# A change to a kernel

A Trainium2 kernel in raw Bass. Each change is traced through the code before it is run; then its result is given, and at the end why.

## The inputs

From the reference program:

~~~python
kernel_name = 'mk_decoder_preln_d4_seqx_r8_b6c9bd'
~~~

The reference program's inputs, by name, type and shape:

~~~text
x: float32 [16, 64, 256]
ctx_512: float32 [16, 64, 64]
L0_attn_Wq: float32 [192, 256]
L0_attn_Wk: float32 [192, 256]
L0_attn_Wv: float32 [384, 256]
L0_attn_Wb: float32 [6, 256]
L0_attn_Wa: float32 [6, 256]
L0_attn_A_log: float32 [6]
L0_attn_dt_bias: float32 [6]
L0_attn_conv_wq: float32 [192, 4]
L0_attn_conv_wk: float32 [192, 4]
L0_attn_conv_wv: float32 [384, 4]
L0_attn_Wg: float32 [384, 256]
L0_attn_norm_w: float32 [64]
L0_attn_Wo: float32 [256, 384]
L0_ffn_gate_w: float32 [256, 8]
L0_ffn_fc1_w: float32 [8, 256, 256]
L0_ffn_fc1_b: float32 [8, 256]
L0_ffn_fc2_w: float32 [8, 256, 256]
L0_ffn_fc2_b: float32 [8, 256]
L0_ffn_alpha: float32 [8]
L1_attn_Wa: float32 [64, 256]
L1_attn_ba: float32 [64]
L1_attn_Wb: float32 [64, 256]
L1_attn_bb: float32 [64]
L1_attn_Wout: float32 [256, 64]
L1_attn_bout: float32 [256]
L1_xattn_Wq: float32 [2048, 256]
L1_xattn_w_kc_q: float32 [16, 128, 192]
L1_xattn_w_kc_kv: float32 [16, 128, 64]
L1_xattn_W_qr: float32 [16, 192, 64]
L1_xattn_W_kr: float32 [16, 64, 64]
L1_xattn_Wo: float32 [256, 2048]
L1_ffn_Wg: float32 [8, 256, 256]
L1_ffn_Wu: float32 [8, 256, 256]
L1_ffn_Wd: float32 [8, 256, 256]
L1_ffn_Ga: float32 [2, 256, 64]
L1_ffn_Gb: float32 [2, 64, 256]
L1_ffn_Ua: float32 [2, 256, 64]
L1_ffn_Ub: float32 [2, 64, 256]
L1_ffn_Da: float32 [2, 256, 64]
L1_ffn_Db: float32 [2, 64, 256]
L1_ffn_Wr: float32 [256, 8]
L1_ffn_temperature: float32 [1]
L2_attn_Wq: float32 [16, 256, 16]
L2_attn_bq: float32 [16, 16]
L2_attn_Wk: float32 [16, 256, 16]
L2_attn_bk: float32 [16, 16]
L2_attn_Wv: float32 [16, 256, 16]
L2_attn_bv: float32 [16, 16]
L2_attn_Wo: float32 [256, 256]
L2_attn_bo: float32 [256]
L2_xattn_Wq: float32 [2048, 256]
L2_xattn_w_kc_q: float32 [16, 128, 192]
L2_xattn_w_kc_kv: float32 [16, 128, 64]
L2_xattn_W_qr: float32 [16, 192, 64]
L2_xattn_W_kr: float32 [16, 64, 64]
L2_xattn_Wo: float32 [256, 2048]
L2_ffn_weight: float32 [256, 256]
L2_ffn_scale: float32 [256]
L2_ffn_expert_masks: float32 [32, 256, 256]
L2_ffn_router_w: float32 [32, 256]
L3_attn_Wq_a: float32 [256, 192]
L3_attn_q_norm_w: float32 [192]
L3_attn_Wq_b: float32 [192, 3072]
L3_attn_Wk_rope: float32 [256, 64]
L3_attn_Wkv_a: float32 [256, 64]
L3_attn_kv_norm_w: float32 [64]
L3_attn_Wkv_b: float32 [64, 4096]
L3_attn_Wo: float32 [2048, 256]
L3_ffn_A: float32 [8, 64, 256]
L3_ffn_Bw: float32 [8, 256, 64]
L3_ffn_Wg: float32 [8, 256]
~~~

## The kernel

This version passes the check below. Parts that the changes do not touch are left out, as marked.

~~~python
from contextlib import ExitStack, contextmanager
import concourse.bass as bass
from concourse import mybir
P = 128
BATCH, SEQ, D = 16, 64, 256
TOK = BATCH * SEQ
NT = TOK // P
KC = D // P
BANK = 512
EPS_LN = 1e-5
ALU = mybir.AluOpType
ACT = mybir.ActivationFunctionType
# ... lines 13 to 19 left out
STAGES = list(range(11))
# ... lines 21 to 42 left out
class Kit:
    @contextmanager
    def stage(self, *names):
# ... lines 46 to 50 left out
        self.former = list(named.values())
# ... lines 52 to 65 left out
def bc(ap, dim, n):
    lst = [list(p) for p in ap.ap]
# ... lines 68 to 93 left out
    nc, x, h, hT, ps = k.nc, k.x, k.h, k.hT, k.ps
# ... lines 95 to 192 left out
def row_on_all(ap, n=P):
    return bass.AP(tensor=ap.tensor, offset=ap.offset, ap=[[0, n]] + [list(p) for p in ap.ap])
# ... lines 195 to 211 left out
    nc, ps, x = k.nc, k.ps, k.x
# ... lines 213 to 439 left out
    nc, ps, x = k.nc, k.ps, k.x
# ... lines 441 to 608 left out
    nc, ps = k.nc, k.ps
# ... lines 610 to 694 left out
def stage_L1_both(k, w):
    nc, ps = k.nc, k.ps
# ... lines 697 to 709 left out
    with k.stage("proj", "tanh", "cut", "scan", "out", "hb", "xh", "xs", "vzero", "vals", "c1", "c1s", "c2", "c2s", "nf", "nfs",
# ... lines 711 to 802 left out
        def _(act):
# ... lines 804 to 819 left out
            for g, dst in enumerate((a, b)):
# ... lines 821 to 922 left out
def stage_L2_xattn(k, w):
    nc, ps = k.nc, k.ps
# ... lines 925 to 939 left out
    swapped = bass.AP(tensor=swapped.tensor, offset=swapped.offset + BANK,
                      ap=[list(swapped.ap[0]), [-BANK, 2]] + [list(e) for e in swapped.ap[2:]])
# ... lines 942 to 1025 left out
    nc, ps = k.nc, k.ps
# ... lines 1027 to 1186 left out
        attend(k, block, s, t, lambda h: (0, P), lambda h: qb[:, h % 3, :],
               {"pe": lambda pe, h: pe_q(pe, 2 * h), "pe_b": lambda pe, h: pe_q(pe, 2 * h + 1),
                "act": lambda act, h: act_q(act, 2 * h), "act_b": lambda act, h: act_q(act, 2 * h + 1),
                "dve": lambda dve, h: dve_q(dve, 2 * h), "dve_b": lambda dve, h: dve_q(dve, 2 * h + 1), "ready": lambda h: 2 * h + 2}, 192 ** -0.5, causal=k.causal, turned=False)
class First:
    def __init__(self, room, E):
        self.mx, self.eq, self.mr = room.take(NT), room.take(NT, E), room.take(NT)
def pick_first(k, chain, vals, f, sel, picked=None):
    nc = k.nc
    E = vals.shape[-1]
    chain.step(nc.vector.tensor_reduce(f.mx, vals, AX.X, ALU.max))
    chain.step(nc.vector.tensor_tensor(f.eq, vals, bc(f.mx, 2, E), ALU.is_equal))
    chain.step(nc.vector.tensor_tensor(f.eq, f.eq, bc(k.rev[:, 0:E], 1, NT), ALU.mult))
    chain.step(nc.vector.tensor_reduce(f.mr, f.eq, AX.X, ALU.max))
    if picked is None:
        chain.step(nc.vector.tensor_tensor(sel, f.eq, bc(f.mr, 2, E), ALU.is_equal))
    else:
        nc.vector.tensor_tensor(sel, f.eq, bc(f.mr, 2, E), ALU.is_equal).then_inc(picked, 1)
def softmax_rows(k, dve, chain, s, logits, pr, mx, sm):
    nc = k.nc
    E = pr.shape[-1]
    chain.step(nc.vector.tensor_reduce(mx, logits, AX.X, ALU.max))
    nc.vector.tensor_tensor(pr, logits, bc(mx, 2, E), ALU.subtract).then_inc(s["shifted"], 1)
    dve.wait_ge(s["exps"], 1)
    chain.step(nc.vector.tensor_reduce(sm, pr, AX.X, ALU.add))
    chain.step(nc.vector.reciprocal(sm, sm))
    chain.step(nc.vector.tensor_tensor(pr, pr, bc(sm, 2, E), ALU.mult))
def route_logits(k, pe, w_router, E, bank, sem):
    for j in range(NT):
        for c in range(KC):
            last = k.nc.tensor.matmul(k.ps[:, bank, j * E:(j + 1) * E], k.hT[:, c, j * P:(j + 1) * P],
                                      w_router[:, c, :], start=c == 0, stop=c == KC - 1)
    last.then_inc(sem, 1)
def load_L0_ffn(k, w, sem):
    d, eng, r = k.dram, k.nc.sync, w.region
    w.fc1, w.fc2 = r.take(8, KC, D), r.take(8, KC, D)
    w.gate, w.b1, w.b2, w.alpha = r.take(KC, 8), r.take(2, 8), r.take(D, rows=8), r.take(8)
    p = "L0_ffn_"
    eng.dma_start(w.gate, d[p + "gate_w"].rearrange("(c p) e -> p c e", p=P)).then_inc(sem, 16)
    eng.dma_start(w.b1, d[p + "fc1_b"]).then_inc(sem, 16)
    eng.dma_start(w.b2, d[p + "fc2_b"]).then_inc(sem, 16)
    eng.dma_start(w.alpha, row_on_all(d[p + "alpha"])).then_inc(sem, 16)
    for e in range(8):
        eng.dma_start(w.fc1[:, e], d[p + "fc1_w"][e].rearrange("(c p) i -> p c i", p=P)).then_inc(sem, 16)
        eng.dma_start(w.fc2[:, e], d[p + "fc2_w"][e].rearrange("(c p) i -> p c i", p=P)).then_inc(sem, 16)
    return 16 * 20
def stage_L0_ffn(k, w):
    nc, ps, x, E = k.nc, k.ps, k.x, 8
    k.work.clear()
    r = k.work
    pr, sel, sel2, rest, comb = (r.take(NT, E) for _ in range(5))
    f = First(r, E)
    mx, sm = r.take(NT), r.take(NT)
    act1 = r.take(2, KC, TOK)
    combT = r.take(TOK, rows=E)
    h_top, h_rest = k.rounded.take(KC, TOK, dt=F32R), k.rounded.take(KC, TOK, dt=F32R)
    w_top, w_rest = k.rounded.take(2, KC, P, dt=F32R), k.rounded.take(2, KC, P, dt=F32R)
    half_weights = lambda q: w.fc1[:, q // 2, :, (q % 2) * P:(q % 2 + 1) * P]
    with k.stage("h_top", "h_rest", "w_top", "w_rest", "logits", "shifted", "exps", "chain", "comb", "combT", "cT", "h1", "gelu", "y", "acc", "bias", "biased",
                 *NORM_SEMS) as (block, s):
        def accumulate_bank(i):
            return ps[:, 4 + i, :].rearrange("p (a d) -> p a d", a=2)
        @block.tensor
        def _(pe):
            pe.wait_ge(w.sem, w.loaded)
            route_logits(k, pe, w.gate, E, 7, s["logits"])
            for e in range(E + 1):
                if e < E:
                    for m in range(2):
                        q = 2 * e + m
                        pe.wait_ge(s["w_rest"], q + 1)
                        if e == 0:
                            pe.wait_ge(s["h_rest"], KC)
                        for half in range(2):
                            n = 4 * e + 2 * m + half
                            if e:
                                pe.wait_ge(s["gelu"], n - 3)
                            for c in range(KC):
                                for part, (a, b) in enumerate(((w_top, h_top), (w_top, h_rest), (w_rest, h_top))):
                                    last = nc.tensor.matmul(ps[:, 2 * m + half, :], a[:, q % 2, c, :],
# ... lines 1267 to 1273 stand in the diff
                    last.then_inc(s["combT"], 1)
                    pe.wait_ge(s["cT"], 1)
                    for i in range(4):
                        for jj in range(2):
                            j = 2 * i + jj
                            last = nc.tensor.matmul(ps[:, 4 + i, jj * D:(jj + 1) * D], combT[:, j * P:(j + 1) * P], w.b2,
                                                    start=True, stop=True)
                        last.then_inc(s["bias"], 1)
                if e >= 1:
                    pe.wait_ge(s["gelu"], 4 * e)
                    for i in range(4):
                        if e >= 2:
                            pe.wait_ge(s["acc"], 8 * (e - 2) + 2 * i + 2)
                        else:
                            pe.wait_ge(s["biased"], i + 1)
                        for jj in range(2):
                            j = 2 * i + jj
                            for c in range(KC):
                                last = nc.tensor.matmul(ps[:, 4 + i, jj * D:(jj + 1) * D], act1[:, (e - 1) % 2, c, j * P:(j + 1) * P],
                                                        w.fc2[:, e - 1, c, :], start=c == 0, stop=c == KC - 1)
                        last.then_inc(s["y"], 1)
            for i in range(NT // 2):
                norm_turn(k, s, pe, i, (0, 1))
        @block.gpsimd
        def _(pool):
            for q in range(2 * E):
                pool.wait_ge(s["w_top"], q + 1)
                nc.gpsimd.tensor_tensor(w_rest[:, q % 2], half_weights(q), w_top[:, q % 2], ALU.subtract).then_inc(s["w_rest"], 1)
        def round_weights(act, q):
            nc.scalar.copy(w_top[:, q % 2], half_weights(q)).then_inc(s["w_top"], 1)
        @block.scalar
        def _(act):
            for c in range(KC):
                nc.scalar.copy(h_top[:, c, :], k.hT[:, c, :]).then_inc(s["h_top"], 1)
            act.wait_ge(w.sem, w.loaded)
            round_weights(act, 0)
            round_weights(act, 1)
            act.wait_ge(s["shifted"], 1)
            nc.scalar.activation(pr, pr, ACT.Exp).then_inc(s["exps"], 1)
            for e in range(E):
                if e >= 2:
                    act.wait_ge(s["y"], 4 * (e - 1))
                for m in range(2):
                    for half in range(2):
                        act.wait_ge(s["h1"], 4 * e + 2 * m + half + 1)
                        nc.scalar.activation(act1[:, e % 2, m, half * BANK:(half + 1) * BANK], ps[:, 2 * m + half, :], ACT.Gelu,
                                             bias=w.b1[:, m, e:e + 1]).then_inc(s["gelu"], 1)
                    if e + 1 < E:
                        round_weights(act, 2 * e + m + 2)
            norm_scalar_part(k, s, act, (0, 1))
        @block.vector
        def _(dve):
            chain = Chain(dve, s["chain"])
            for c in range(KC):
                dve.wait_ge(s["h_top"], c + 1)
                nc.vector.tensor_tensor(h_rest[:, c, :], k.hT[:, c, :], h_top[:, c, :], ALU.subtract).then_inc(s["h_rest"], 1)
            dve.wait_ge(w.sem, w.loaded)
            dve.wait_ge(s["logits"], 1)
            softmax_rows(k, dve, chain, s, ps[:, 7, 0:NT * E].rearrange("p (j e) -> p j e", e=E), pr, mx, sm)
            pick_first(k, chain, pr, f, sel)
            chain.step(nc.vector.scalar_tensor_tensor(rest, sel, -2.0, pr, ALU.mult, ALU.add))
            pick_first(k, chain, rest, f, sel2)
            chain.step(nc.vector.tensor_tensor(sel, sel, sel2, ALU.add))
            chain.step(nc.vector.tensor_tensor(pr, pr, sel, ALU.mult))
            chain.step(nc.vector.tensor_reduce(sm, pr, AX.X, ALU.add))
            chain.step(nc.vector.reciprocal(sm, sm))
            chain.step(nc.vector.tensor_tensor(pr, pr, bc(sm, 2, E), ALU.mult))
            nc.vector.tensor_tensor(comb, pr, bc(w.alpha, 1, NT), ALU.mult).then_inc(s["comb"], 1)
            dve.wait_ge(s["combT"], 1)
            nc.vector.tensor_copy(combT, ps[0:E, 5:7, :].rearrange("p a b -> p (a b)")).then_inc(s["cT"], 1)
            for i in range(4):
                dve.wait_ge(s["bias"], i + 1)
                nc.vector.tensor_tensor(x[:, 2 * i:2 * i + 2, :], x[:, 2 * i:2 * i + 2, :], accumulate_bank(i), ALU.add).then_inc(s["biased"], 1)
            dve.wait_ge(s["biased"], 4)
            for e in range(E):
                for j in range(NT):
                    if j % 2 == 0:
                        dve.wait_ge(s["y"], 4 * e + j // 2 + 1)
                    if e:
                        dve.wait_ge(s["acc"], 8 * (e - 1) + j + 1)
                    nc.vector.scalar_tensor_tensor(x[:, j, :], accumulate_bank(j // 2)[:, j % 2, :], comb[:, j, e:e + 1], x[:, j, :],
                                                   ALU.mult, ALU.add).then_inc(s["acc"], 1)
                    if e == E - 1 and j % 2:
                        dve.wait_ge(s["acc"], 8 * e + j + 1)
                        norm_front(k, s, dve, j // 2)
                        if j > 1:
                            norm_back(k, s, dve, j // 2 - 1)
            norm_back(k, s, dve, NT // 2 - 1)
def load_L1_ffn(k, w, sem):
    d, eng, r = k.dram, k.nc.sync, w.region
    w.g, w.u, w.d = r.take(8, KC, D), r.take(8, KC, D), r.take(8, KC, D)
    w.low = [(r.take(2, D, rows=64), r.take(2, D, rows=64)) for _ in range(3)]
    w.router, w.temp = r.take(KC, 8), r.take(1)
    p = "L1_ffn_"
    eng.dma_start(w.router, d[p + "Wr"].rearrange("(c p) e -> p c e", p=P)).then_inc(sem, 16)
    eng.dma_start(w.temp, row_on_all(d[p + "temperature"])).then_inc(sem, 16)
    for (a, b), n in zip(w.low, "GUD"):
        eng.dma_start(a, d[p + n + "aT"].rearrange("e r d -> r e d")).then_inc(sem, 16)
        eng.dma_start(b, d[p + n + "b"].rearrange("e r d -> r e d")).then_inc(sem, 16)
    for e in range(8):
        for t, n in ((w.g, "Wg"), (w.u, "Wu"), (w.d, "Wd")):
            eng.dma_start(t[:, e], d[p + n][e].rearrange("(c p) i -> p c i", p=P)).then_inc(sem, 16)
    return 16 * (8 + 24)
def stage_L1_ffn(k, w):
    import math
    nc, ps, x, E = k.nc, k.ps, k.x, 8
    CENTER, LOWER, UPPER = 1.0 / math.e, 0.5 - math.log(4.0 / 3.0), 0.5
    k.work.clear()
    r = k.work
    z, dist, fb, sel, sel2, zone, wt = (r.take(NT, E) for _ in range(7))
    f = First(r, E)
    sm, sm2, ne = r.take(NT), r.take(NT), r.take(NT)
    mid = r.take(2, KC, TOK)
# ... lines 1387 to 1393 stand in the diff
            return [(t, e, c, ab) for t, ab in zip((w.g, w.u, w.d), w.low) for e in range(2) for c in range(KC)]
        @block.tensor
# ... lines 1396 to 1406 stand in the diff
                    for m in range(2):
                        q = 2 * e + m
                        pe.wait_ge(s["w_rest"], 2 * q + 2)
                        for half in range(2):
                            n = 4 * e + 2 * m + half
                            if n >= 2:
                                pe.wait_ge(s["mid"], n - 1)
                            for i in range(2):
                                for c in range(KC):
                                    for part, (a, b) in enumerate(((w_top, h_top), (w_top, h_rest), (w_rest, h_top))):
                                        last = nc.tensor.matmul(ps[:, 2 * (n % 2) + i, :], a[:, q % 2, i, c, :],
# ... lines 1418 to 1423 stand in the diff
                        if e >= 2:
                            pe.wait_ge(s["acc"], 8 * (e - 2) + 2 * i + 2)
                        for jj in range(2):
# ... lines 1427 to 1433 stand in the diff
        @block.gpsimd
        def _(pool):
            for q in range(2 * E):
                pool.wait_ge(s["w_top"], 2 * q + 2)
# ... lines 1438 to 1443 stand in the diff
        def _(act):
# ... lines 1445 to 1451 stand in the diff
            act.wait_ge(s["dist"], 1)
            nc.scalar.activation(wt, dist, ACT.Exp, scale=-1.0 / 0.1).then_inc(s["expd"], 1)
            nc.scalar.activation(fb, dist, ACT.Exp, scale=-1.0 / 0.3).then_inc(s["expd"], 1)
            for n in range(4 * E):
                act.wait_ge(s["gu"], n + 1)
                if n >= 2:
                    act.wait_ge(s["mid"], n - 1)
                nc.scalar.activation(sil[:, n % 2, :], ps[:, 2 * (n % 2), :], ACT.Silu).then_inc(s["silu"], 1)
                if n % 2 == 0 and n // 2 + 1 < 2 * E:
                    round_weights(act, n // 2 + 1)
            norm_scalar_part(k, s, act, (0, 1))
        @block.vector
        def _(dve):
            chain = Chain(dve, s["chain"])
            for c in range(KC):
                dve.wait_ge(s["h_top"], c + 1)
                nc.vector.tensor_tensor(h_rest[:, c, :], k.hT[:, c, :], h_top[:, c, :], ALU.subtract).then_inc(s["h_rest"], 1)
            dve.wait_ge(w.sem, w.loaded)
# ... lines 1470 to 1479 stand in the diff
            chain.step(nc.vector.tensor_scalar(dist, z, CENTER, None, ALU.subtract))
            nc.vector.scalar_tensor_tensor(dist, dist, -1.0, dist, ALU.mult, ALU.max).then_inc(s["dist"], 1)
            dve.wait_ge(s["expd"], 2)
            chain.step(nc.vector.tensor_tensor(wt, wt, zone, ALU.mult))
            chain.step(nc.vector.tensor_reduce(sm, wt, AX.X, ALU.add))
            chain.step(nc.vector.tensor_scalar(ne, sm, 1e-8, None, ALU.is_lt))
            pick_first(k, chain, fb, f, sel)
            chain.step(nc.vector.scalar_tensor_tensor(zone, sel, -2.0, fb, ALU.mult, ALU.add))
            pick_first(k, chain, zone, f, sel2)
            chain.step(nc.vector.tensor_tensor(sel, sel, sel2, ALU.add))
            chain.step(nc.vector.tensor_tensor(fb, fb, sel, ALU.mult))
            chain.step(nc.vector.tensor_reduce(sm2, fb, AX.X, ALU.add))
            chain.step(nc.vector.tensor_scalar(sm2, sm2, 1e-8, None, ALU.max))
            chain.step(nc.vector.reciprocal(sm2, sm2))
            chain.step(nc.vector.tensor_tensor(sm2, sm2, ne, ALU.mult))
            chain.step(nc.vector.tensor_tensor(fb, fb, bc(sm2, 2, E), ALU.mult))
            chain.step(nc.vector.tensor_scalar(ne, ne, -1.0, 1.0, ALU.mult, ALU.add))
            chain.step(nc.vector.tensor_tensor(wt, wt, bc(ne, 2, E), ALU.mult))
            chain.step(nc.vector.tensor_tensor(wt, wt, fb, ALU.add))
            chain.step(nc.vector.tensor_reduce(sm, wt, AX.X, ALU.add))
# ... lines 1500 to 1505 stand in the diff
                    dve.wait_ge(s["silu"], n + 1)
                    if i == 0 and e >= 2:
                        dve.wait_ge(s["y"], 4 * (e - 1))
                    nc.vector.tensor_tensor(mid[:, e % 2, i // 2, (i % 2) * BANK:(i % 2 + 1) * BANK], sil[:, n % 2, :],
                                            ps[:, 2 * (n % 2) + 1, :], ALU.mult).then_inc(s["mid"], 1)
            def accumulate(e):
                for j in range(NT):
                    if j % 2 == 0:
# ... lines 1514 to 1520 stand in the diff
                        norm_front(k, s, dve, j // 2)
                        if j > 1:
                            norm_back(k, s, dve, j // 2 - 1)
            for e in range(E):
                products(e)
                if e:
                    accumulate(e - 1)
            accumulate(E - 1)
            norm_back(k, s, dve, NT // 2 - 1)
def load_L2_ffn(k, w, sem):
    d, eng, r = k.dram, k.nc.sync, w.region
    w.mask = r.take(32, KC, D)
    w.wT, w.router, w.scale = k.fixed.take(KC, D), k.fixed.take(KC, 32), k.fixed.take(D)
    p = "L2_ffn_"
    eng.dma_start(w.wT, d[p + "weightT"].rearrange("(c p) o -> p c o", p=P)).then_inc(sem, 16)
    eng.dma_start(w.router, d[p + "routerT"].rearrange("(c p) e -> p c e", p=P)).then_inc(sem, 16)
    eng.dma_start(w.scale, row_on_all(d[p + "scale"])).then_inc(sem, 16)
    for e in range(32):
        eng.dma_start(w.mask[:, e], d[p + "masksT"][e].rearrange("(c p) o -> p c o", p=P)).then_inc(sem, 16)
    return 16 * 35
BLOCKS = (TOK - 32) // P + 32
def stage_L2_ffn(k, w):
    nc, ps, x, h, E = k.nc, k.ps, k.x, k.h, 32
    MAGIC = 1.5 * 2 ** 23
    GROUP, LOADS, STORES, TURNED, WEIGHTS = 3, 4, 3, 3, 4
    groups = BLOCKS // GROUP
    assert groups * GROUP == BLOCKS
    k.work.clear()
    r = k.work
    pr, sel = r.take(NT, E), r.take(NT, E, dt=BF16)
    f = First(r, E)
    mx, sm = r.take(NT), r.take(NT)
    before, every = r.take(P, dt=BF16), r.take(P, dt=BF16)
    step, number = r.take(NT), r.take(BLOCKS)
    above, place = r.take(E, NT), r.take(NT, E)
    count, nblk, ends, base, one = (r.take(E) for _ in range(5))
    spot = r.take(NT, dt=U32)
    past, passed = r.take(BLOCKS, E), r.take(BLOCKS)
    table = r.take(BLOCKS, dt=I32)
    slots, sortedT = r.take(LOADS, GROUP, D), r.take(TURNED, KC, P)
    ys, weight = r.take(STORES, GROUP, D), r.take(WEIGHTS, KC, D)
    back = slots.rearrange("p a n d -> p (a n) d")[:, 0:NT, :]
    flat = w.mask.rearrange("p e c o -> p (e c o)")
    by_group = lambda t: t.rearrange("(g n p) d -> g p n d", n=GROUP, p=P)
    sorted_in, sorted_out = by_group(k.sorted_in), by_group(k.sorted_out)
    with k.stage("logits", "shifted", "exps", "chain", "ternary", "masked", "order", "sel", "ranks", "spots", "table",
                 "sent", "slots0", "slots1", "slots2", "slots3", "sorted", "sortedT", "y", "ys", "kept0", "kept1", "kept2",
                 *(f"back{j}" for j in range(NT)), "added", *NORM_SEMS) as (block, s):
        loaded = lambda g: (s[f"slots{g % LOADS}"], 16 * (g // LOADS + 1))
        kept = lambda g: (s[f"kept{g % STORES}"], 16 * (g // STORES + 1))
        @block.tensor
        def _(pe):
            def turn(b):
                g, n = divmod(b, GROUP)
                if n == 0:
                    pe.wait_ge(*loaded(g))
                if b >= 4:
                    pe.wait_ge(s["sortedT"], b - 3)
                for c in range(KC):
                    last = nc.tensor.transpose(ps[:, b % 4, c * P:(c + 1) * P], slots[:, g % LOADS, n, c * P:(c + 1) * P], k.ident)
                last.then_inc(s["sorted"], 1)
            def apply(b):
                pe.wait_ge(s["sortedT"], b + 1)
                pe.wait_ge(s["masked"], b + 1)
                if b >= 4:
                    pe.wait_ge(s["ys"], b - 3)
                for c in range(KC):
                    last = nc.tensor.matmul(ps[:, 4 + b % 4, 0:D], sortedT[:, b % TURNED, c, :], weight[:, b % WEIGHTS, c, :],
                                            start=c == 0, stop=c == KC - 1)
                last.then_inc(s["y"], 1)
            pe.wait_ge(w.sem, w.loaded)
            route_logits(k, pe, w.router, E, 7, s["logits"])
            pe.wait_ge(s["order"], 3)
            pe.wait_ge(s["sel"], 1)
            nc.tensor.matmul(ps[:, 5, 0:NT * E], every, sel.rearrange("p j e -> p (j e)"), start=True, stop=True)
            nc.tensor.matmul(ps[:, 6, 0:NT * E], before, sel.rearrange("p j e -> p (j e)"), start=True, stop=False)
            for j in range(NT - 1):
                last = nc.tensor.matmul(ps[:, 6, (j + 1) * E:NT * E].rearrange("p (j e) -> p j e", e=E), every,
                                        bc(sel[:, j, :], 1, NT - 1 - j), start=False, stop=j == NT - 2)
            last.then_inc(s["ranks"], 1)
            turn(0)
            turn(1)
            for b in range(BLOCKS):
                if b + 2 < BLOCKS:
                    turn(b + 2)
                apply(b)
            for i in range(NT // 2):
                norm_turn(k, s, pe, i, (0, 1))
        @block.scalar
# ... lines 1610 to 1721 left out
def stage_L3_ffn(k, w):
    nc, ps, x, E, R = k.nc, k.ps, k.x, 8, 64
# ... lines 1724 to 1729 left out
    low, lowT = r.take(2, BANK), r.take(2, BANK)
    with k.stage("logits", "shifted", "exps", "chain", "low", "kept", "turned", "copied", "y", "added") as (block, s):
        @block.tensor
        def _(pe):
            pe.wait_ge(w.sem, w.loaded)
            route_logits(k, pe, w.router, E, 7, s["logits"])
            for i in range(NT + 2):
                if i < NT:
# ... lines 1738 to 1741 left out
                    last.then_inc(s["low"], 1)
                if 1 <= i <= NT:
# ... lines 1744 to 1747 left out
                    for q in range(4):
                        last = nc.tensor.transpose(ps[:, 2 + j % 2, q * P:(q + 1) * P], low[:, j % 2, q * P:(q + 1) * P], k.ident)
# ... lines 1750 to 1768 left out
        def _(dve):
# ... lines 1770 to 1775 left out
            for j in range(NT + 2):
                if j < NT:
                    dve.wait_ge(s["low"], j + 1)
                    if j >= 2:
                        dve.wait_ge(s["turned"], j - 1)
                    nc.vector.tensor_tensor(low[:, j % 2, :].rearrange("p (e r) -> p e r", r=R),
# ... lines 1782 to 1797 left out
def stage_L2_attn(k, w):
    nc, ps, x = k.nc, k.ps, k.x
# ... lines 1800 to 1807 left out
    with k.stage("bk", "qk", "copied", "xb") as (block, s):
        @block.tensor
        def _(pe):
            pe.wait_ge(w.sem, w.loaded)
            for i, t in enumerate((w.q, w.k)):
# ... lines 1813 to 2008 left out
def stage_L0_attn(k, w):
    nc, ps, x = k.nc, k.ps, k.x
# ... lines 2011 to 2163 left out
    with k.stage(*names) as (block, s):
# ... lines 2165 to 2173 left out
        def _(pe):
            def decays(h):
# ... lines 2176 to 2178 left out
                for half, own in enumerate(halves):
# ... lines 2180 to 2182 left out
            def products(h, q, bank):
                n, rows = h // 3, slice(32 * (h % 3), 32 * (h % 3) + 32)
                for j in range(NT):
                    for half, own in enumerate(halves):
# ... lines 2187 to 2197 left out
            def turn(h):
                pe.wait_ge(s["R1"], h + 1)
                for j in range(NT):
                    for half, own in enumerate(halves):
# ... lines 2202 to 2204 left out
            def first(h, l):
# ... lines 2206 to 2211 left out
                for j in range(NT):
                    for half, own in enumerate(halves):
# ... lines 2214 to 2216 left out
            def second(h, l):
# ... lines 2218 to 2222 left out
                if l < 5:
                    for j in range(NT):
                        for half, own in enumerate(halves):
                            nc.tensor.matmul(ps[own, 3 * (h % 2) + 1, j * SEQ:(j + 1) * SEQ], Rm[h % 4][own, j, :],
                                             Wm[h % 2][own, j, :], start=True, stop=True, tile_position=(SEQ * half, SEQ * half))
                for j in range(NT):
                    for half, own in enumerate(halves):
# ... lines 2230 to 2232 left out
            def solve(h):
                pe.wait_ge(s["R"], nth(h, 5, 5))
                for j in range(NT):
                    for half, own in enumerate(halves):
# ... lines 2237 to 2240 left out
            def outputs(h):
                pe.wait_ge(s["Us"], h + 1)
                for j in range(NT):
                    for half, own in enumerate(halves):
# ... lines 2245 to 2487 left out
def decoder(nc, dram, out):
    with ExitStack() as ctx:
# ... lines 2490 to 2495 left out
        k.ps = ctx.enter_context(nc.psum_tensor("ps", [P, 8, BANK], F32))
# ... lines 2497 to 2519 left out
        for n, layer in enumerate(STAGES):
# ... lines 2521 to 2627 left out
~~~

## The check

Each version is built for the chip and then run in the instruction-level simulator with its race detector on. The run must end, and the outputs must be finite and agree with the reference within bounds. A version can fail by a data race, a semaphore race, a deadlock, NaN or inf, wrong values, a read of memory that it has not written, or a refusal by the build. The simulator fills memory that was never written with NaN and refuses most reads of bytes that still belong to an earlier tile. The race detector takes semaphore waits and drains, with what follows from them, as order. Queue order serves between TensorE's matmuls and transposes, except in the row-tile case below; on another engine it does not order a compute instruction's write after an earlier compute instruction's read, whatever the distance. It also counts as data races, when nothing orders them, two engines on one PSUM bank and 32-partition quadrant, reads included; two matmuls from different row tiles of one tiling mode into one bank and quadrant; and two Pool instructions in which different Q7 cores both read or both write the same 16 partitions, the cores being counted from each operand's start partition. A wait on an engine's compute instruction covers its earlier compute instructions. Most reads of SBUF or PSUM bytes last written under another tensor's name are refused, padding included.

## Change 1, to the kernel above

~~~diff
--- before.py
+++ after.py
@@ -1267,7 +1267,7 @@
                                                             b[:, c, half * BANK:(half + 1) * BANK],
                                                             start=c == 0 and part == 0, stop=c == KC - 1 and part == 2)
                             last.then_inc(s["h1"], 1)
-                if e == 0:
+                if e == 1:
                     pe.wait_ge(s["comb"], 1)
                     for j in range(NT):
                         last = nc.tensor.transpose(ps[0:E, 5 + j // 4, (j % 4) * P:(j % 4 + 1) * P], comb[:, j, :], k.ident)
@@ -1387,7 +1387,8 @@
     sil = r.take(2, BANK)
     h_top, h_rest = k.rounded.take(KC, TOK, dt=F32R), k.rounded.take(KC, TOK, dt=F32R)
     w_top, w_rest = k.rounded.take(2, 2, KC, P, dt=F32R), k.rounded.take(2, 2, KC, P, dt=F32R)
-    half_weights = lambda q: [t[:, q // 2, :, (q % 2) * P:(q % 2 + 1) * P] for t in (w.g, w.u)]
+    TURN = (2, 3, 4, 5, 6, 7, 0, 1)
+    half_weights = lambda q: [t[:, TURN[q // 2], :, (q % 2) * P:(q % 2 + 1) * P] for t in (w.g, w.u)]
     with k.stage("h_top", "h_rest", "w_top", "w_rest", "low", "lowed", "logits", "z", "sig", "dist", "expd", "chain", "gu", "silu", "mid", "y", "acc",
                  *NORM_SEMS) as (block, s):
         def low_targets():
@@ -1396,11 +1397,12 @@
         def _(pe):
             pe.wait_ge(w.sem, w.loaded)
             route_logits(k, pe, w.router, E, 7, s["logits"])
-            for n, (_, e, c, (a, b)) in enumerate(low_targets()):
-                last = nc.tensor.matmul(ps[:, n // 2, (n % 2) * D:(n % 2 + 1) * D], a[:, e, c * P:(c + 1) * P], b[:, e, :],
-                                        start=True, stop=True)
-            last.then_inc(s["low"], 1)
-            pe.wait_ge(s["lowed"], 6)
+            def low_rank(part):
+                for n, (_, e, c, (a, b)) in list(enumerate(low_targets()))[6 * part:6 * part + 6]:
+                    last = nc.tensor.matmul(ps[:, 4 + n // 2 % 3, (n % 2) * D:(n % 2 + 1) * D], a[:, e, c * P:(c + 1) * P], b[:, e, :],
+                                            start=True, stop=True)
+                last.then_inc(s["low"], 1)
+            low_rank(0)
             pe.wait_ge(s["h_rest"], KC)
             for e in range(E + 1):
                 if e < E:
@@ -1418,6 +1420,11 @@
                                                                 b[:, c, half * BANK:(half + 1) * BANK],
                                                                 start=c == 0 and part == 0, stop=c == KC - 1 and part == 2)
                             last.then_inc(s["gu"], 1)
+                if e == 0:
+                    pe.wait_ge(s["lowed"], 3)
+                    low_rank(1)
+                if e == 1:
+                    pe.wait_ge(s["lowed"], 6)
                 if e >= 1:
                     pe.wait_ge(s["mid"], 4 * e)
                     for i in range(4):
@@ -1427,7 +1434,7 @@
                             j = 2 * i + jj
                             for c in range(KC):
                                 last = nc.tensor.matmul(ps[:, 4 + i, jj * D:(jj + 1) * D], mid[:, (e - 1) % 2, c, j * P:(j + 1) * P],
-                                                        w.d[:, e - 1, c, :], start=c == 0, stop=c == KC - 1)
+                                                        w.d[:, TURN[e - 1], c, :], start=c == 0, stop=c == KC - 1)
                         last.then_inc(s["y"], 1)
             for i in range(NT // 2):
                 norm_turn(k, s, pe, i, (0, 1))
@@ -1438,6 +1445,8 @@
                 for i, t in enumerate(half_weights(q)):
                     nc.gpsimd.tensor_tensor(w_rest[:, q % 2, i], t, w_top[:, q % 2, i], ALU.subtract).then_inc(s["w_rest"], 1)
         def round_weights(act, q):
+            if q == 12:
+                act.wait_ge(s["lowed"], 6)
             for i, t in enumerate(half_weights(q)):
                 nc.scalar.copy(w_top[:, q % 2, i], t).then_inc(s["w_top"], 1)
         @block.scalar
@@ -1445,7 +1454,6 @@
             for c in range(KC):
                 nc.scalar.copy(h_top[:, c, :], k.hT[:, c, :]).then_inc(s["h_top"], 1)
             act.wait_ge(w.sem, w.loaded)
-            act.wait_ge(s["lowed"], 6)
             round_weights(act, 0)
             act.wait_ge(s["z"], 1)
             nc.scalar.activation(z, z, ACT.Sigmoid).then_inc(s["sig"], 1)
@@ -1470,10 +1478,13 @@
             dve.wait_ge(s["logits"], 1)
             chain.step(nc.vector.reciprocal(w.temp, w.temp))
             nc.vector.tensor_scalar(z, ps[:, 7, 0:NT * E].rearrange("p (j e) -> p j e", e=E), w.temp, None, ALU.mult).then_inc(s["z"], 1)
-            dve.wait_ge(s["low"], 1)
-            for n in range(0, 12, 2):
-                t, e = low_targets()[n][0:2]
-                nc.vector.tensor_tensor(t[:, e], t[:, e], ps[:, n // 2, :].rearrange("p (c d) -> p c d", c=2), ALU.add).then_inc(s["lowed"], 1)
+            def add_low(part):
+                dve.wait_ge(s["low"], part + 1)
+                for n in range(6 * part, 6 * part + 6, 2):
+                    t, e = low_targets()[n][0:2]
+                    nc.vector.tensor_tensor(t[:, e], t[:, e], ps[:, 4 + n // 2 % 3, :].rearrange("p (c d) -> p c d", c=2),
+                                            ALU.add).then_inc(s["lowed"], 1)
+            add_low(0)
             dve.wait_ge(s["sig"], 1)
             chain.step(nc.vector.tensor_scalar(zone, z, LOWER, None, ALU.is_ge))
             chain.step(nc.vector.scalar_tensor_tensor(zone, z, UPPER, zone, ALU.is_le, ALU.mult))
@@ -1500,6 +1511,7 @@
             chain.step(nc.vector.tensor_scalar(sm, sm, 1e-8, None, ALU.max))
             chain.step(nc.vector.reciprocal(sm, sm))
             chain.step(nc.vector.tensor_tensor(wt, wt, bc(sm, 2, E), ALU.mult))
+            add_low(1)
             def products(e):
                 for i in range(4):
                     n = 4 * e + i
@@ -1514,7 +1526,7 @@
                         dve.wait_ge(s["y"], 4 * e + j // 2 + 1)
                     if e:
                         dve.wait_ge(s["acc"], 8 * (e - 1) + j + 1)
-                    nc.vector.scalar_tensor_tensor(x[:, j, :], ps[:, 4 + j // 2, (j % 2) * D:(j % 2 + 1) * D], wt[:, j, e:e + 1], x[:, j, :],
+                    nc.vector.scalar_tensor_tensor(x[:, j, :], ps[:, 4 + j // 2, (j % 2) * D:(j % 2 + 1) * D], wt[:, j, TURN[e]:TURN[e] + 1], x[:, j, :],
                                                    ALU.mult, ALU.add).then_inc(s["acc"], 1)
                     if e == E - 1 and j % 2:
                         dve.wait_ge(s["acc"], 8 * e + j + 1)
~~~

### Trace

1. The hunks, in order.
   - Hunk 1 (`stage_L0_ffn`, PE): the combine/bias block moves from `if e == 0:` to `if e == 1:`. It touches banks 5, 6 (transposes), banks 4..7 (bias), and `comb`, `combT`, `cT`, `bias`.
   - Hunk 2 (`stage_L1_ffn`): adds `TURN = (2, 3, 4, 5, 6, 7, 0, 1)`; `half_weights` indexes `w.g`, `w.u` through it.
   - Hunk 3 (PE): the twelve low-rank matmuls become `low_rank(part)`, six each, in banks 4..6 instead of 0..5, with one `low` increment per part; the wait `lowed >= 6` is removed here.
   - Hunk 4 (PE): after the expert matmuls, e == 0 waits `lowed >= 3` and runs `low_rank(1)`; e == 1 waits `lowed >= 6`.
   - Hunk 5 (PE): `w.d[:, TURN[e - 1]]`.
   - Hunks 6 and 7 (ACT): `lowed >= 6` moves from before `round_weights(act, 0)` to inside it at q == 12.
   - Hunk 8 (DVE): `add_low(part)`; part 0 runs after `z`.
   - Hunk 9 (DVE): `add_low(1)` after the last `wt` step, before the `products` loop.
   - Hunk 10 (DVE): the weight column becomes `wt[:, j, TURN[e]:TURN[e] + 1]`.

2. Hunk 1: can PE stall? At e = 0, PE issues h1 groups n = 0..3 into banks 0..3, and `if e:` skips the gelu wait. At e = 1, n = 4..7 wait `gelu >= n - 3`, that is 1..4. ACT supplies these after `h1` 1..4. The weights for q = 2, 3 need `w_rest` 3 and 4. ACT rounds q = 2 after `h1 >= 2` and q = 3 after `h1 >= 4`, and Pool follows `w_top`. ACT's e = 0 and e = 1 passes have no `y` wait; e = 2 waits `y >= 4`. PE gives that at the end of e = 1, after `comb`, which depends on DVE, `logits` and `exps` alone. No cycle.

3. Hunk 1: are banks and buffers still ordered? The transposes write banks 5 and 6, which DVE copies after `combT`, and PE waits `cT >= 1` before the bias matmuls in 4..7. Bank 7's logits are read by `softmax_rows` before `comb`, which PE waits for. The e = 1 expert output then waits `biased >= i + 1` before overwriting bank 4 + i. DVE reads `bias` at i + 1 and `y` at `4 * e + j // 2 + 1`, both counts unchanged. `act1` has two slots, and ACT's e = 2 write to slot 0 waits `y >= 4`, which follows the e = 1 reads. Hunk 1 closes.

4. Hunk 2, 5 and 10: is the permutation consistent? Turn index e = 0 rounds expert 2, multiplies by `w.d[:, 2]` at PE loop e = 1 through `TURN[0]`, and is scaled by `wt` column 2. The middle turn 4 takes expert 6 in all three. The last turn 7 takes expert 1: q = 14, 15, `w.d[:, 1]`, column 1. Pool subtracts with the same `half_weights(q)`. The eight entries cover 0..7 once, so only the sum order changes.

5. Hunk 3: the target order is `w.g` e0, `w.g` e1, `w.u` e0, `w.u` e1, `w.d` e0, `w.d` e1, each for c = 0, 1. Part 0 is n = 0..5 with `4 + n // 2 % 3` giving 4, 4, 5, 5, 6, 6. Part 1 is n = 6..11, where n // 2 is 3, 4, 5, again giving 4, 5, 6. The DVE expression is the same, stepping n by two, so each tensor receives its own bank. Each part has three `lowed` increments, making 3 then 6. The operands are `w.low` tensors, loaded before `pe.wait_ge(w.sem, w.loaded)` passes. Legal and correctly indexed.

6. Hunks 6 and 7: do the early roundings read weights that are being modified? Turns 0..5 (q = 0..11) use experts 2..7, and the low-rank add touches experts 0 and 1 only. q = 12 has `TURN[6]` = 0 and waits `lowed >= 6`; q = 13..15 follow on the same engine. Pool's reads for q >= 12 follow `w_top` from that point. `w.d` experts 0 and 1 are read at PE loop e = 7 and 8, after the e == 1 wait. Closed for data order.

7. Banks for the expert pipeline: gate and up use `2 * (n % 2) + i`, so 0..3, disjoint from 4..6. `low_rank(1)` rewrites 4..6 after `lowed >= 3`, that is after DVE has read part 0. Expert output in 4..7 follows `lowed >= 6`; bank 7's `z` read is earlier on DVE and a wait on a later DVE increment covers it. No race is visible.

8. Hunks 4 and 9: does the pair of waits on `low` and `mid` close? PE at e = 0 runs m = 0: n = 0 and n = 1 have no mid wait. At m = 1, q = 1, half = 0, n = 2: `if n >= 2: pe.wait_ge(s["mid"], n - 1)`, so `mid >= 1`. At n = 3 it is `mid >= 2`. The added block `if e == 0: pe.wait_ge(s["lowed"], 3); low_rank(1)` sits at the level of `if e < E`, after all four n. So the second `low` increment follows PE's wait for `mid >= 1`.

9. Who raises `mid`? Only `nc.vector.tensor_tensor(mid[...], sil[...], ps[...], ALU.mult).then_inc(s["mid"], 1)` in `products(e)`. It is called from `for e in range(E): products(e)`. The call `add_low(1)` stands before that loop in DVE's stream. Its first line is `dve.wait_ge(s["low"], part + 1)`, here `low >= 2`.

10. The values: `low_rank(0)` leaves `low` = 1, DVE passes `add_low(0)`, and `lowed` = 3. ACT does `sig`, `expd` and the silu for n = 0 and 1, after `gu` 1 and 2. ACT at n = 2 waits `gu >= 3`. PE stands at n = 2 on `mid >= 1` with `mid` = 0. DVE finishes `wt` and stands at `low >= 2` with `low` = 1. Pool finishes q = 1 and waits for `w_top` of q = 2. That rounding follows ACT's n = 2 silu, so it cannot come.

11. Could anything break the cycle? `low` is incremented only in `low_rank`, at its last matmul, and PE executes its stream in program order, so `low_rank(1)` is not issued past a semaphore wait. `mid` has no other source. DVE is strict FIFO per the Trainium skill's PSUM page, so `products(0)` cannot overtake the wait. The definition of `products` after `add_low(1)` alters nothing, since its call is later still. The cycle PE(`mid`) and DVE(`low`) is certain on every schedule.

12. Weighing: the permutation, banks, counts and rounding order hold in steps 2 to 7. The forecast is a stop in `stage_L1_ffn`: PE at n = 2 of expert turn 0 waits for `mid >= 1`, while DVE waits in `add_low(1)` for `low >= 2`. No race or wrong value found earlier competes with it. A deadlock is expected.

Verdict before the run: it deadlocks (chance of passing: 2 in 100).

### Result

The version deadlocked.

~~~text
DeadlockException: Deadlock detected!
simulate(): machine quiescent with 64 timeline(s) still parked — deadlock:
  core 0 I-6499: parked on SemWait { wait: SyncWait { sync_type: semaphore, id: 134, ant_name: Some("mid_11"), wait_mode: sem_ge_imm, wait_value: Some(1), wait_reg: None }, receive_overhead_ns: 29 }
  core 0 I-6517: parked on DeviceAcq
~~~

## Trying a fix

Steps 8 to 11 found it: I-6499's parked wait, `mid_11` for 1, is PE's at n = 2; the DVE's line is not named. `add_low(1)` before `products(0)` set it off. Moving it behind `products(0)` keeps PE's order; its increments still precede the `lowed` waits for 6.

~~~diff
--- before.py
+++ after.py
@@ -1512,5 +1512,4 @@
             chain.step(nc.vector.reciprocal(sm, sm))
             chain.step(nc.vector.tensor_tensor(wt, wt, bc(sm, 2, E), ALU.mult))
-            add_low(1)
             def products(e):
                 for i in range(4):
@@ -1538,4 +1537,6 @@
                 if e:
                     accumulate(e - 1)
+                else:
+                    add_low(1)
             accumulate(E - 1)
             norm_back(k, s, dve, NT // 2 - 1)
~~~

`products(0)` raises `mid` to 4, PE finishes n = 3 and runs `low_rank(1)`, and DVE then passes `low >= 2` and brings `lowed` to 6 before `products(1)`. PE's n = 4 and 5 need only `mid` 3 and 4; n = 6 follows `products(1)`. Banks 4 to 6 stay guarded by `lowed` at 3 and 6. The remaining risk is a fault in left-out lines or the changed sum order, and both look small. Chance of passing: 93 in 100.

The patched version passed the check.

The run confirms that both stages end with right values and no race; no run tested a hunk alone, and the patched version was not run on a chip. The patch cures the fault; the part 1 adds now stand between `products(0)` and `products(1)`. In the forecast, `n = 6` follows only the first product of `products(1)`, `mid >= 5`. By the code, issuing `low_rank(1)` with its wait for `lowed >= 3` on PE ahead of `n = 2` would break the cycle too; that was not run.

## Why change 1 failed

The rule comes from the code: a queue waits in program order, so two queues stop for good when the increment that each waits for stands behind the other's wait. Before the change, all twelve low-rank matmuls and their single `low` increment preceded PE's expert loop. A chip would hang too; the Trainium skill's page on debugging hangs names unsatisfiable semaphore waits as a cause.

The trace in hindsight. The forecast of a deadlock was right, and steps 8 to 11 decided it.

Step 2 is false in "depends on DVE, `logits` and `exps` alone": VectorE also waits `h_top` and `w.loaded` before `comb`. Both are met without PE, so that step's conclusion stands.

The patched version keeps the moved bias block, `TURN` and banks 4..6, and its pass bears out the conclusions of steps 2 to 7 as far as the check goes. The deciding waits and increments are all printed; the body of `Chain`, through which VectorE reaches `add_low(1)` in step 10, is left out.

To carry over. When a matmul group is moved behind a software pipeline's first trips, list the waits now ahead of it on its queue, and check that none of them needs, directly or through other queues, an instruction that stands behind the consumer engine's wait for the moved group.
